# Reworked tail of the expert accumulation and the final transpose-back: expert 7 joins the pooled sum, and the last matmuls are grouped per output half

A Trainium2 kernel in raw Bass, reviewed for correctness before it was run.

## The reference

~~~python
import numpy as np
import jax
import jax.numpy as jnp
def _softmax(x, axis=-1):
    return jax.nn.softmax(x, axis=axis)
def _gelu(x):
    return jax.nn.gelu(x, approximate=True)
def _silu(x):
    return jax.nn.silu(x)
def _sigmoid(x):
    return jax.nn.sigmoid(x)
def _layernorm(x, axis=-1, eps=1e-05):
    m = jnp.mean(x, axis=axis, keepdims=True)
    v = jnp.var(x, axis=axis, keepdims=True)
    return (x - m) / jnp.sqrt(v + eps)
def _scatter_add(tgt, idx, src, axis=0):
    return tgt.at[idx].add(src)
def _segment_sum(src, seg, n):
    return jax.ops.segment_sum(src, seg, n)
kernel_name = 'mk_decoder_preln_d1_seqx_r8_90b70a'
def setup_inputs(seed: int=0):
    np.random.seed(seed)
    _w = jnp.asarray
    def _rec_inputs():
        import jax
        import jax.numpy as jnp
        _rk = jax.random.key(seed)
        x = -0.0003929 + 0.9999 * jax.random.normal(jax.random.fold_in(_rk, 1), (8, 56, 128), jnp.float32)
        _lenS = 56 - jax.random.randint(jax.random.fold_in(_rk, 7), (8,), 0, max(1, 56 // 4) + 1, jnp.int32)
        _lenS2 = 1500 - jax.random.randint(jax.random.fold_in(_rk, 8), (8,), 0, max(1, 1500 // 4) + 1, jnp.int32)
        _ctx_1024P = jax.random.normal(jax.random.fold_in(_rk, 11), (8, 16, 128), jnp.float32)
        _ctx_1024c = jax.random.dirichlet(jax.random.fold_in(_rk, 511), 0.3 * jnp.ones((16,), jnp.float32), (8, 1500))
        _ctx_1024t = jnp.einsum('bsk,bkd->bsd', _ctx_1024c, _ctx_1024P)
        _ctx_1024t = _ctx_1024t * jax.lax.rsqrt(jnp.mean(jnp.square(_ctx_1024t)) + 1e-12) * 0.953939
        ctx_1024 = 2.81802e-05 + 1.00001 * (_ctx_1024t + 0.3 * jax.random.normal(jax.random.fold_in(_rk, 611), (8, 1500, 128), jnp.float32))
        return (x, ctx_1024)
    x, ctx_1024 = _rec_inputs()
    def _L0_attn_setup():
        import jax, jax.numpy as jnp
        import numpy as np
        N_EMBD = 128
        N_HEAD = 16
        HEAD_DIM = N_EMBD // N_HEAD
        KV_RANK = 32
        Q_RANK = 64
        ROPE_DIM = 32
        B, T = (2, 256)
        EPS = 1e-06
        def _rope_tables(T, dim):
            inv_freq = 1.0 / 10000.0 ** (np.arange(0, dim, 2, dtype=np.float32) / dim)
            t = np.arange(T, dtype=np.float32)
            freqs = np.outer(t, inv_freq)
            emb = np.concatenate([freqs, freqs], -1)
            return (jnp.asarray(np.cos(emb)), jnp.asarray(np.sin(emb)))
        def _apply_rope(x, cos, sin):
            d2 = x.shape[-1] // 2
            x1, x2 = (x[..., :d2], x[..., d2:])
            rot = jnp.concatenate([-x2, x1], axis=-1)
            return x * cos[None, None, :, :] + rot * sin[None, None, :, :]
        key = jax.random.key(seed)
        ks = jax.random.split(key, 10)
        def w(k, fan_in, fan_out):
            return jax.random.normal(k, (fan_in, fan_out), dtype=jnp.float32) * fan_in ** (-0.5)
        return {'x': jax.random.normal(ks[0], (B, T, N_EMBD), dtype=jnp.float32), 'W_kv': w(ks[1], N_EMBD, KV_RANK), 'g_kv': jnp.ones((KV_RANK,), dtype=jnp.float32), 'W_kdec': w(ks[2], KV_RANK, N_HEAD * HEAD_DIM), 'W_vdec': w(ks[3], KV_RANK, N_HEAD * HEAD_DIM), 'W_q': w(ks[4], N_EMBD, Q_RANK), 'W_qdec': w(ks[5], Q_RANK, N_HEAD * HEAD_DIM), 'W_krope': w(ks[6], N_EMBD, N_HEAD * ROPE_DIM), 'W_qrope': w(ks[7], Q_RANK, N_HEAD * ROPE_DIM), 'W_o': w(ks[8], N_HEAD * HEAD_DIM, N_EMBD)}
    _L0_attn_all = _L0_attn_setup()
    _L0_attn_in = {k: v for k, v in _L0_attn_all.items() if k in ('W_kv', 'g_kv', 'W_kdec', 'W_vdec', 'W_q', 'W_qdec', 'W_krope', 'W_qrope', 'W_o')}
    del _L0_attn_all
    def _L0_xattn_setup():
        import jax, jax.numpy as jnp
        import numpy as np
        import math
        B, L, D = (4, 512, 128)
        M = 32
        EPS = 1e-06
        key = jax.random.key(seed)
        kq, kk, kv, kp = jax.random.split(key, 4)
        Q = jax.random.normal(kq, (B, L, D), dtype=jnp.float32)
        K = jax.random.normal(kk, (B, L, D), dtype=jnp.float32)
        V = jax.random.normal(kv, (B, L, D), dtype=jnp.float32)
        projection = jax.random.normal(kp, (M, D), dtype=jnp.float32)
        return {'Q': Q, 'K': K, 'V': V, 'projection': projection}
    _L0_xattn_all = _L0_xattn_setup()
    _L0_xattn_in = {k: v for k, v in _L0_xattn_all.items() if k in ('projection',)}
    del _L0_xattn_all
    def _L0_ffn_setup():
        import jax, jax.numpy as jnp
        import numpy as np
        B, T, D, H, E, TOPK = (2, 256, 128, 512, 8, 2)
        def sq_relu(x):
            return jnp.square(jax.nn.relu(x))
        key = jax.random.key(seed)
        ks = jax.random.split(key, 6)
        s = 0.02
        return {'x': jax.random.normal(ks[0], (B, T, D), dtype=jnp.float32), 'W_router': jax.random.normal(ks[1], (D, E), dtype=jnp.float32) * s, 'W_up': jax.random.normal(ks[2], (E, D, H), dtype=jnp.float32) * s, 'W_down': jax.random.normal(ks[3], (E, H, D), dtype=jnp.float32) * s, 'W_sh_up': jax.random.normal(ks[4], (D, H), dtype=jnp.float32) * s, 'W_sh_down': jax.random.normal(ks[5], (H, D), dtype=jnp.float32) * s}
    _L0_ffn_all = _L0_ffn_setup()
    _L0_ffn_in = {k: v for k, v in _L0_ffn_all.items() if k in ('W_router', 'W_up', 'W_down', 'W_sh_up', 'W_sh_down')}
    del _L0_ffn_all
    return {'x': x, 'ctx_1024': ctx_1024, 'L0_attn_W_kv': _L0_attn_in['W_kv'], 'L0_attn_g_kv': _L0_attn_in['g_kv'], 'L0_attn_W_kdec': _L0_attn_in['W_kdec'], 'L0_attn_W_vdec': _L0_attn_in['W_vdec'], 'L0_attn_W_q': _L0_attn_in['W_q'], 'L0_attn_W_qdec': _L0_attn_in['W_qdec'], 'L0_attn_W_krope': _L0_attn_in['W_krope'], 'L0_attn_W_qrope': _L0_attn_in['W_qrope'], 'L0_attn_W_o': _L0_attn_in['W_o'], 'L0_xattn_projection': _L0_xattn_in['projection'], 'L0_ffn_W_router': _L0_ffn_in['W_router'], 'L0_ffn_W_up': _L0_ffn_in['W_up'], 'L0_ffn_W_down': _L0_ffn_in['W_down'], 'L0_ffn_W_sh_up': _L0_ffn_in['W_sh_up'], 'L0_ffn_W_sh_down': _L0_ffn_in['W_sh_down']}
def reference(x, ctx_1024, L0_attn_W_kv, L0_attn_g_kv, L0_attn_W_kdec, L0_attn_W_vdec, L0_attn_W_q, L0_attn_W_qdec, L0_attn_W_krope, L0_attn_W_qrope, L0_attn_W_o, L0_xattn_projection, L0_ffn_W_router, L0_ffn_W_up, L0_ffn_W_down, L0_ffn_W_sh_up, L0_ffn_W_sh_down):
    import jax
    import jax.numpy as jnp
    def _L0_attn_ref(x, W_kv, g_kv, W_kdec, W_vdec, W_q, W_qdec, W_krope, W_qrope, W_o):
        import jax, jax.numpy as jnp
        import numpy as np
        N_EMBD = 128
        N_HEAD = 16
        HEAD_DIM = N_EMBD // N_HEAD
        KV_RANK = 32
        Q_RANK = 64
        ROPE_DIM = 32
        B, T = (2, 256)
        EPS = 1e-06
        def _rope_tables(T, dim):
            inv_freq = 1.0 / 10000.0 ** (np.arange(0, dim, 2, dtype=np.float32) / dim)
            t = np.arange(T, dtype=np.float32)
            freqs = np.outer(t, inv_freq)
            emb = np.concatenate([freqs, freqs], -1)
            return (jnp.asarray(np.cos(emb)), jnp.asarray(np.sin(emb)))
        def _apply_rope(x, cos, sin):
            d2 = x.shape[-1] // 2
            x1, x2 = (x[..., :d2], x[..., d2:])
            rot = jnp.concatenate([-x2, x1], axis=-1)
            return x * cos[None, None, :, :] + rot * sin[None, None, :, :]
        Bx, Tx, C = x.shape
        kv_c = x @ W_kv
        kv_c = kv_c * jax.lax.rsqrt(jnp.mean(kv_c * kv_c, axis=-1, keepdims=True) + EPS) * g_kv
        q_c = x @ W_q
        def heads(y, d):
            return y.reshape(Bx, Tx, N_HEAD, d).transpose(0, 2, 1, 3)
        k_content = heads(kv_c @ W_kdec, HEAD_DIM)
        v = heads(kv_c @ W_vdec, HEAD_DIM)
        q_content = heads(q_c @ W_qdec, HEAD_DIM)
        k_rope = heads(x @ W_krope, ROPE_DIM)
        q_rope = heads(q_c @ W_qrope, ROPE_DIM)
        cos, sin = _rope_tables(Tx, ROPE_DIM)
        q_rope = _apply_rope(q_rope, cos, sin)
        k_rope = _apply_rope(k_rope, cos, sin)
        q = jnp.concatenate([q_content, q_rope], axis=-1)
        k = jnp.concatenate([k_content, k_rope], axis=-1)
        scale = 1.0 / jnp.sqrt(jnp.float32(q.shape[-1]))
        scores = jnp.einsum('bhqd,bhkd->bhqk', q, k) * scale
        causal = jnp.tril(jnp.ones((Tx, Tx), dtype=bool))
        scores = jnp.where(causal[None, None], scores, jnp.float32(-jnp.inf))
        attn = jax.nn.softmax(scores, axis=-1)
        out = jnp.einsum('bhqk,bhkd->bhqd', attn, v)
        out = out.transpose(0, 2, 1, 3).reshape(Bx, Tx, N_HEAD * HEAD_DIM)
        return out @ W_o
    def _L0_xattn_ref(Q, K, V, projection):
        import jax, jax.numpy as jnp
        import numpy as np
        import math
        B, L, D = (4, 512, 128)
        M = 32
        EPS = 1e-06
        d_model = Q.shape[-1]
        m = projection.shape[0]
        inv_sqrt_d = 1.0 / math.sqrt(d_model)
        rf_q = jnp.exp(jnp.einsum('bld,md->blm', Q * inv_sqrt_d, projection)) / math.sqrt(m)
        rf_k = jnp.exp(jnp.einsum('bld,md->blm', K * inv_sqrt_d, projection))
        KV = jnp.einsum('blm,bld->bmd', rf_k, V)
        Z = jnp.sum(rf_k, axis=1)
        out = jnp.einsum('blm,bmd->bld', rf_q, KV)
        normalizer = jnp.einsum('blm,bm->bl', rf_q, Z) + EPS
        return out / normalizer[..., None]
    def _L0_ffn_ref(x, W_router, W_up, W_down, W_sh_up, W_sh_down):
        import jax, jax.numpy as jnp
        import numpy as np
        B, T, D, H, E, TOPK = (2, 256, 128, 512, 8, 2)
        def sq_relu(x):
            return jnp.square(jax.nn.relu(x))
        Bb, Tt, Dd = x.shape
        x_flat = x.reshape(-1, Dd)
        N = x_flat.shape[0]
        logits = x_flat @ W_router
        probs = jax.nn.sigmoid(logits)
        topk_probs, topk_idx = jax.lax.top_k(probs, TOPK)
        topk_probs = topk_probs / (jnp.sum(topk_probs, axis=-1, keepdims=True) + 1e-06)
        combine = jnp.zeros((N, E), dtype=x.dtype).at[jnp.arange(N)[:, None], topk_idx].add(topk_probs)
        out = sq_relu(x_flat @ W_sh_up) @ W_sh_down
        for e in range(E):
            h = sq_relu(x_flat @ W_up[e])
            out = out + combine[:, e:e + 1] * (h @ W_down[e])
        return out.reshape(Bb, Tt, Dd)
    x = x + _L0_attn_ref(_layernorm(x, axis=-1), L0_attn_W_kv, L0_attn_g_kv, L0_attn_W_kdec, L0_attn_W_vdec, L0_attn_W_q, L0_attn_W_qdec, L0_attn_W_krope, L0_attn_W_qrope, L0_attn_W_o)
    x = x + _L0_xattn_ref(_layernorm(x, axis=-1), ctx_1024, ctx_1024, L0_xattn_projection)
    x = x + _L0_ffn_ref(_layernorm(x, axis=-1), L0_ffn_W_router, L0_ffn_W_up, L0_ffn_W_down, L0_ffn_W_sh_up, L0_ffn_W_sh_down)
    return x
_drawn_inputs = setup_inputs
def setup_inputs(seed=0):
    import zlib
    import numpy as np
    out = dict(_drawn_inputs(seed))
    spreads = {'L0_attn_g_kv': (1.0, 0.2)}
    factors = {'L0_ffn_W_router': 3.853,
     'L0_ffn_W_up': 3.716,
     'L0_ffn_W_down': 3.391,
     'L0_ffn_W_sh_up': 3.259,
     'L0_ffn_W_sh_down': 2.92}
    for name, (base, spread) in spreads.items():
        noise = np.random.default_rng([zlib.crc32(name.encode()), seed]).standard_normal(out[name].shape)
        drawn = base * np.exp(spread * noise) if base else spread * noise
        out[name] = jnp.asarray(drawn.astype(out[name].dtype))
    for name, factor in factors.items():
        out[name] = (out[name] * factor).astype(out[name].dtype)
    return out
~~~

## The kernel before

This version passed the check below.

Parts that the change does not touch are left out, as marked.

~~~python
from contextlib import ExitStack
import concourse.bass as bass
from concourse import mybir
import numpy as np
F32 = mybir.dt.float32
F32R = mybir.dt.float32r
U32 = mybir.dt.uint32
ALU = mybir.AluOpType
ACT = mybir.ActivationFunctionType
AX_X = mybir.AxisListType.X
B, T, D = 8, 56, 128
H, HD, RD = 16, 8, 32
KVR, QR = 32, 64
L, M = 1500, 32
E, HID = 8, 512
LN_EPS, RMS_EPS, XN_EPS, TOPK_EPS = 1e-5, 1e-6, 1e-6, 1e-6
SLOT = 64
PAIRS = B // 2
QK = HD + RD
HP = H // 2
VW = HD + 1
NT = B * T
GR = 4
CT = -(-L // 128)
GL = CT * 32
CW = D + 2
RING = 2
CHUNKS = HID // 128
NCH = (E + 1) * CHUNKS
PIECE = 6
NPC = NCH // PIECE
PPP = 2 * NPC // PAIRS
AHEAD = 3
DONE = (B - 2) * T
LATE = 3
LATE_AT = (3, 11, 19)
WARM = 3
WARM_KV, WARM_KT = 4, 2
WARM_RFQ, WARM_Y3 = 2, 2
NEG = -3.0e38
W128 = dict(xpad=PAIRS * 128, ident=128, wkv=KVR, wq=QR, proj=M, krope=H * RD, wo=D, router=E, mask=T, cos=RD, sin=RD, iota=E)
COL = {}
for _k, _n in W128.items():
    COL[_k] = (sum(v for v in list(W128.values())[:len(COL)]), _n)
N_X = W128["xpad"]
N_A = N_X + sum(W128[k] for k in ("ident", "wkv", "wq", "proj"))
N_W = sum(W128.values())
def decoder_layer(nc, pack128, wqcat, pack32, ctx_nat, ctx_tr, w_up, w_down, share, out):
    with ExitStack() as stack:
        def sb(name, shape, dt=F32):
            return stack.enter_context(nc.sbuf_tensor(name, shape, dt))
        def sem(name):
            return stack.enter_context(nc.semaphore(name))
# ... lines 54 to 60 left out
        wraw = sb("wraw", [128, 2, PIECE, 128])
        wuh, wul = sb("wuh", [128, NCH, 128], F32R), sb("wul", [128, NCH, 128], F32R)
        wdh, wdl = sb("wdh", [128, NCH, 128], F32R), sb("wdl", [128, NCH, 128], F32R)
        stats = sb("stats", [128, 3, PAIRS, 6])
        mv = sb("mv", [128, 3, PAIRS, 2])
        vpe = sb("vpe", [128, 3, PAIRS])
        rstd = sb("rstd", [128, 3, PAIRS])
        mhalf = sb("mhalf", [128, PAIRS])
        y1 = sb("y1", [128, PAIRS, 128])
        yT = sb("yT", [128, PAIRS, 128])
        qcT = sb("qcT", [QR, PAIRS, 128])
        kvss = sb("kvss", [128, PAIRS])
        kvms = sb("kvms", [128, PAIRS])
        kvrs = sb("kvrs", [128, PAIRS])
        kvnT = sb("kvnT", [KVR, PAIRS, 128])
        vv = sb("vv", [128, B, HP, 2 * VW])
        rt = [sb(f"rt{i}", [128, H, RD]) for i in range(2)]
        qtok = sb("qtok", [128, H, SLOT])
        ktok = sb("ktok", [128, H, SLOT])
        qT = sb("qT", [128, HP, 128])
        kT = sb("kT", [128, HP, 128])
        sm = sb("sm", [128, 2, HP, T])
        mx = sb("mx", [128, 2, HP])
        pr = sb("pr", [128, HP, 2, SLOT])
        pT = sb("pT", [128, HP, 128])
        rs = sb("rs", [128, H])
        at = sb("at", [128, H, HD])
        atT = sb("atT", [128, 128])
        x1 = sb("x1", [128, PAIRS, 128])
        y2 = sb("y2", [128, 128])
        y2T = sb("y2T", [128, 128])
        rfq = sb("rfq", [M, 128])
        rf = sb("rf", [128, GL])
        rft = sb("rft", [128, CT, M])
        rfs = sb("rfs", [128, CT, 2, M], F32R)
        kvlh = sb("kvlh", [2 * M, 2 * CW])
        kvs = sb("kvs", [M, B, D + 1])
        den = sb("den", [128, 2])
        x2 = sb("x2", [128, PAIRS, 128])
        y3 = sb("y3", [128, 128])
        y3T = sb("y3T", [128, PAIRS, 128])
        y3h, y3l = sb("y3h", [128, PAIRS, 128], F32R), sb("y3l", [128, PAIRS, 128], F32R)
        gate = sb("gate", [128, 3, PAIRS, E])
        top = sb("top", [128, PAIRS, 8])
        topi = sb("topi", [128, PAIRS, 8], U32)
        topf = sb("topf", [128, PAIRS, 2])
        tden = sb("tden", [128, 3, PAIRS])
        sel = sb("sel", [128, 5, PAIRS, E])
        RA = stack.enter_context(nc.psum_tensor("RA", [128, 2, 512], F32))
        RB = stack.enter_context(nc.psum_tensor("RB", [128, 2, 512], F32))
        M0 = stack.enter_context(nc.psum_tensor("M0", [128, 512], F32))
        X0 = stack.enter_context(nc.psum_tensor("X0", [128, 512], F32))
        C0 = stack.enter_context(nc.psum_tensor("C0", [128, 512], F32))
        K0 = stack.enter_context(nc.psum_tensor("K0", [128, 512], F32))
        cb = craw[:, 0:E * NT].rearrange("p (e t) -> p e t", e=E)
        hf = craw[:, E * NT:(E + 4) * NT].rearrange("p (k t) -> p k t", k=4)
        hh, hl = (ctxs[:, k * 4 * NT:(k + 1) * 4 * NT].rearrange("p (k t) -> p k t", k=4) for k in range(2))
        rl = [a[:, :, :].rearrange("p h d -> p (h d)")[:, 0:NT] for a in rt]
        ot = qT[:, :, :].rearrange("p j t -> p (j t)")[:, 0:2 * NT].rearrange("p (k t) -> p k t", k=2)
        cT = kT[0:E, 0:4, :]
        acc = kT[:, 4:8, :].rearrange("p q (i t) -> p (q i) t", i=2)
        accv = acc[:, :, 0:T]
        ends = [pr[:, 4 * k:4 * k + 4, :, :].rearrange("p j o t -> p (j o) t") for k in range(2)]
        fin = y1
        kvt, kvsq, kvn = (x1[:, k, :].rearrange("p (q d) -> p q d", q=PAIRS) for k in range(3))
        kvl, kvh = kvlh[0:M, :], kvlh[M:2 * M, :]
        ctxn = craw[:, RING * GR * GL:].rearrange("p (r d) -> p r d", r=RING)
        ctxtv = craw[:, 0:RING * GR * GL].rearrange("p (r g t) -> p r g t", r=RING, g=GR)
        ctxsv = ctxs[:, :].rearrange("p (r j k d) -> p r j k d", r=2, j=CT, k=2)
        ubank = [RA[:, 0, :], RA[:, 1, :], RB[:, 0, :], RB[:, 1, :], M0[:, :]]
        UB = len(ubank)
        obank = [C0[:, :], K0[:, :]]
        fbank = [a[:, 0:256].rearrange("p (q d) -> p q d", q=2) for a in (X0, M0)]
        def on_pool(c):
            return c % 8 in (1, 3, 7) and c < NCH - 2
        def nth(c):
            return c + AHEAD
        def piece(n):
            return n if n < AHEAD else n - AHEAD
        def span(n):
            return slice(0, DONE) if n < AHEAD else slice(DONE, NT) if piece(n) < AHEAD else slice(0, NT)
        def low_count(n):
            return sum(on_pool(piece(k)) == on_pool(piece(n)) for k in range(n + 1))
        def wait_low(engine, n):
            engine.wait_ge(S["hlp"] if on_pool(piece(n)) else S["hlv"], low_count(n))
        def tiles(b):
            return ctxn[:, b % RING, :].rearrange("p (j d) -> p j d", j=CT)
        def col(name):
            a, n = COL[name]
            return pk[:, a:a + n]
        ident = col("ident")
        xin = col("xpad").rearrange("p (q d) -> p q d", q=PAIRS)
        s_x, s_inA, s_inB, s_out = sem("s_x"), sem("s_inA"), sem("s_inB"), sem("s_out")
        s_share = sem("s_share")
        s_cb = [sem("s_cb0"), sem("s_cb1")]
        s_cn = [sem(f"s_cn{i}") for i in range(RING)]
        s_ct = [sem(f"s_ct{i}") for i in range(RING)]
        s_w = [sem("s_w0"), sem("s_w1")]
        names = """pads ln_stat ln_mean ln_eps ln_pow y1 yT qc kvtok kvcp kvsq kvss kvms kvpow kvn kvtp kvnT v vv
            pq pk rq rk qadd kadd qtp ktp qT kT sc idm smx sub prb ptp pT pv rsum atn atp atT wo x1 y2 y2tp y2T
            rfqp rfq xo den drec x2 y3 y3tp y3T y3l cs rf rft fh rfs ch cl ck kvl kvh kvs wh wl lg en one prbs topv topx topf dsum drc selc cmb
            cmtp cT up rl h hh hlv hlp dn ot acc0 accp ftp fin""".split()
        S = {n: sem("s_" + n) for n in names}
        block = stack.enter_context(nc.Block())
        @block.sync
        def _(sp):
            sp.dma_start(pk[:, 0:N_X], pack128[:, 0:N_X]).then_inc(s_x, 16)
            sp.dma_start(pk[:, N_X:N_A], pack128[:, N_X:N_A]).then_inc(s_inA, 16)
            def context_t(b):
                if b >= RING:
                    sp.wait_ge(S["cs"], b - RING + 1)
                sp.dma_start(ctxtv[:, b % RING, :, :], ctx_tr[b]).then_inc(s_ct[b % RING], 16)
            def context_n(b):
                if b >= RING:
                    sp.wait_ge(S["cl"], b - RING + 1)
                sp.dma_start(ctxn[:, b % RING, :], ctx_nat[b]).then_inc(s_cn[b % RING], 16)
            def weights(k):
                if k >= 2:
                    sp.wait_ge(S["wl"], k - 1)
# ... lines 180 to 198 left out
            for e in range(E):
                sp.dma_start(cb[:, e, :], share[e:e + 1, :, :].rearrange("e b t -> e (b t)").broadcast_to([128, NT])).then_inc(s_cb[e > 1], 16)
            weights(k)
            for k in range(2):
# ... lines 203 to 206 left out
        def _(pe):
# ... lines 208 to 314 left out
            for p in range(PAIRS):
# ... lines 316 to 334 left out
                for o in range(2):
                    r = slice(64 * o, 64 * o + SLOT)
                    for j in range(HP):
                        if o == 0 and j % (HP // 2) == 0:
                            pe.wait_ge(S["kT"], 2 * p + 1 + j // (HP // 2))
                        for i in range(2):
# ... lines 341 to 359 left out
                for j in range(HP):
                    mm = pe.transpose(RB[:, j // 4, (j % 4) * 128:(j % 4 + 1) * 128],
                                      pr[:, j, :, :].rearrange("p o t -> p (o t)"), ident)
                    if j % (HP // 2) == HP // 2 - 1:
                        mm.then_inc(S["ptp"], 1)
# ... lines 365 to 385 left out
            attn_out(PAIRS - 1)
            def product_high(bank, wh, wl, xh, first):
                pe.matmul(bank, wh, xh, start=first, stop=False)
                pe.matmul(bank, wl, xh, start=False, stop=False)
            def product_low(bank, wh, xl, last):
                return pe.matmul(bank, wh, xl, start=False, stop=last)
            def tokens(a, b0, b1):
                return a.rearrange("p q (i t) -> p (q i) t", i=2)[:, b0:b1, 0:T]
# ... lines 394 to 398 left out
                return product_low(ubank[c % UB][:, b0 * T:b1 * T], wuh[:, c, :], tokens(y3l[:, :, :], b0, b1), True)
            def up(c):
                if c >= UB:
                    pe.wait_ge(S["h"], nth(c - UB) + 1)
                up_high(c, 0, B)
                up_low(c, 0, B).then_inc(S["up"], 1)
            def router(p):
                return pe.matmul(M0[:, p * E:(p + 1) * E], y3T[:, p, :], col("router"), start=True, stop=True)
            def down(n):
                c, t = piece(n), span(n)
                e, j = divmod(c, CHUNKS)
                if j == 0 and e >= 2:
                    pe.wait_ge(S["acc0"], 1) if e == 2 else pe.wait_ge(S["ot"], e - 2)
                if c % PIECE == 0:
                    pe.wait_ge(S["wl"], NPC + c // PIECE + 1)
                pe.wait_ge(S["hh"], n + 1)
                bank = obank[e % 2][:, t]
                last = j == CHUNKS - 1
                product_high(bank, wdh[:, c, :], wdl[:, c, :], hh[:, c % 4, t], j == 0 and n != nth(0))
                wait_low(pe, n)
                mm = product_low(bank, wdh[:, c, :], hl[:, c % 4, t], last)
                if n >= AHEAD:
                    mm.then_inc(S["dn"], 1)
            p, done = PAIRS - 1, B - 2
            for c in range(4):
                up_high(c, 0, done)
            pe.wait_ge(S["y3l"], p)
            for c in range(4):
                mm = up_low(c, 0, done)
                if c < AHEAD:
                    mm.then_inc(S["up"], 1)
            y2_transpose(p)
            for q in range(p):
                router(q)
            query_features(p)
            pe.wait_ge(S["kvs"], B)
            keep_warm(WARM_RFQ)
            cross_out(p)
            for n in range(AHEAD - 1):
                down(n)
            keep_warm(WARM_Y3)
            y3_transpose(p)
            down(AHEAD - 1)
            pe.wait_ge(S["y3T"], 2 * PAIRS)
            router(p).then_inc(S["lg"], 1)
            for c in range(4):
                up_high(c, done, B)
                if c == 0:
                    pe.wait_ge(S["y3l"], PAIRS)
                up_low(c, done, B).then_inc(S["up"], 1)
            pe.wait_ge(S["en"], 1)
            up(4)
            def back(p, src, first=False, last=False):
                return pe.matmul(fbank[p // 2][:, p % 2, :], src[:, 2 * p:2 * p + 2, :].rearrange("p b t -> p (b t)"), ident,
                                 start=first, stop=last)
            for c in range(NCH):
                if c == NCH - 1:
                    pe.wait_ge(S["h"], nth(c) + 1)
                    pe.wait_ge(S["accp"], E - 2)
                    for p in range(PAIRS):
                        back(p, acc, first=(p % 2 == 0))
                down(nth(c))
                if c + UB < NCH:
                    up(c + UB)
                if c == 3:
                    pe.wait_ge(S["cmb"], 1)
                    for p in range(PAIRS):
                        mm = pe.transpose(X0[0:E, p * 128:(p + 1) * 128], sel[:, 4, p, :], ident)
                    mm.then_inc(S["cmtp"], 1)
            pe.wait_ge(S["ot"], E - 1)
            for p in range(PAIRS):
                back(p, ends[0])
            for p in range(PAIRS):
                pe.wait_ge(S["ot"], E + p // 2)
                mm = back(p, ends[1], last=(p % 2 == 1))
                mm.then_inc(S["ftp"], 1)
        @block.scalar
        def _(act):
            def copy(dst, src, after, n, done, scale=1.0):
                act.wait_ge(S[after], n)
                act.activation(dst, src, ACT.Copy, scale=scale).then_inc(S[done], 1)
            def flat(a):
                return a.rearrange("p a b -> p (a b)")
            def ctx_exp(b):
                act.wait_ge(S["cs"], b + 1)
                if b >= 1:
                    act.wait_ge(S["rft"], b)
                act.activation(rf[:, :], C0[:, 0:GL], ACT.Exp,
                               scale=float(D) ** -0.5).then_inc(S["rf"], 1)
            def ctx_low(b):
                if b >= 1:
                    act.wait_ge(S["kvs"], b)
                copy(kvl[:, :], K0[M:2 * M, 0:2 * CW], "ck", b + 1, "kvl")
            def ctx_high(b):
                act.wait_ge(s_cn[b % RING], 16 * (b // RING + 1))
                if b >= 2:
                    act.wait_ge(S["ck"], b - 1)
                act.activation(ctxsv[:, b % 2, :, 0, :], tiles(b), ACT.Copy).then_inc(S["ch"], 1)
            def weights_high(k):
                act.wait_ge(s_w[k % 2], 16 * (k // 2 + 1))
                j = k % NPC
                act.activation((wuh if k < NPC else wdh)[:, j * PIECE:(j + 1) * PIECE, :], wraw[:, k % 2, :, :],
                               ACT.Copy).then_inc(S["wh"], 1)
            def y3_copies(p):
                copy(y3T[:, p, :], X0[:, 0:128], "y3tp", p + 1, "y3T")
                copy(y3h[:, p, :], X0[:, 0:128], "y3tp", p + 1, "y3T")
            def query_exp(p):
                act.wait_ge(S["rfqp"], p + 1)
                if p >= 1:
                    act.wait_ge(S["xo"], p)
                act.activation(rfq[:, :], X0[0:M, 128:256], ACT.Exp, scale=float(D) ** -0.5).then_inc(S["rfq"], 1)
            copy(flat(yT[:, :, :]), M0[:, :], "yT", 1, "qc")
            ctx_exp(0)
            copy(flat(qcT[:, :, :]), RA[0:QR, 0, :], "kvtok", 2, "kvnT")
            act.wait_ge(s_inB, 48)
            copy(flat(kvnT[:, :, :]), M0[0:KVR, :], "kvtp", 1, "kvnT", scale=p32[:, 256:257])
            def turned_queries(p):
                if p >= 1:
                    act.wait_ge(S["sc"], 2 * p)
                copy(flat(qT[:, :, :]), flat(RA[:, :, :]), "qtp", p + 1, "qT")
            ctx_high(0)
            def half(dst, g, after, p, done):
                copy(flat(dst[:, g * HP // 2:(g + 1) * HP // 2, :]), RB[:, g, :], after, 2 * p + g + 1, done)
            def probabilities(p, o):
                if o == 0:
                    act.wait_ge(S["pads"], 2)
                    if p >= 1:
                        act.wait_ge(S["ptp"], 2 * p)
                act.wait_ge(S["sub"], 2 * p + o + 1)
                act.activation(pr[:, :, o, 0:T], sm[:, o, :, :], ACT.Exp, scale=float(QK) ** -0.5).then_inc(S["prb"], 1)
            turned_queries(0)
            for p in range(PAIRS):
# ... lines 531 to 585 left out
            y3_copies(p)
            relu(nth(0))
            act.wait_ge(S["lg"], 1)
            act.activation(gate[:, 0, :, :], M0[:, 0:PAIRS * E].rearrange("p (q e) -> p q e", q=PAIRS), ACT.Exp,
                           scale=-1.0).then_inc(S["en"], 1)
            for c in range(1, NCH):
                relu(nth(c))
                hidden_high(nth(c - 1))
                if c in LATE_AT:
                    weights_high(2 * NPC - LATE + LATE_AT.index(c))
                if c == 6:
                    copy(flat(cT[:, :, :]), X0[0:E, :], "cmtp", 1, "cT")
            hidden_high(nth(NCH - 1))
        @block.gpsimd
        def _(pool):
            pool.memset(mhalf[:, :], -0.5)
            pool.memset(vv[:, :, :, :], 0.0).then_inc(S["pads"], 1)
            pool.memset(qtok[:, :, QK:SLOT], 0.0)
            pool.memset(ktok[:, :, QK:SLOT], 0.0)
            pool.memset(pr[:, :, :, T:SLOT], 0.0).then_inc(S["pads"], 1)
            def power(dst, src, after, n, done):
                pool.wait_ge(S[after], n)
                pool.tensor_tensor(dst, src, mhalf[:, 0:src.shape[1]], ALU.pow).then_inc(S[done], 1)
            pool.wait_ge(S["pads"], 2)
            power(rstd[:, 0, :], vpe[:, 0, :], "ln_eps", 1, "ln_pow")
            power(kvrs[:, :], kvms[:, :], "kvms", 1, "kvpow")
            def low(dst, src, high, done):
                pool.tensor_tensor(dst, src, high.bitcast(F32), ALU.subtract).then_inc(S[done], 1)
            def ctx_lows(b):
                pool.wait_ge(S["ch"], b + 1)
                low(ctxsv[:, b % 2, :, 1, :], tiles(b), ctxsv[:, b % 2, :, 0, :], "cl")
            def weights_low(k):
                pool.wait_ge(S["wh"], k + 1)
                h, l = (wuh, wul) if k < NPC else (wdh, wdl)
                j = k % NPC
                low(l[:, j * PIECE:(j + 1) * PIECE, :], wraw[:, k % 2, :, :], h[:, j * PIECE:(j + 1) * PIECE, :], "wl")
            def ln_power(k, p):
                power(rstd[:, k, p:p + 1], vpe[:, k, p:p + 1], "ln_eps", 2 * p + k + 1, "ln_pow")
            ctx_lows(0)
            for p in range(PAIRS):
                if p >= 1:
                    ln_power(1, p - 1)
                ctx_lows(2 * p + 1)
                if p < PAIRS - 1:
                    weights_low(PPP * p)
                    weights_low(PPP * p + 1)
                if p >= 1:
                    ln_power(2, p - 1)
                if p < PAIRS - 1:
                    ctx_lows(2 * p + 2)
                    weights_low(PPP * p + 2)
            def hidden_low(n):
                c, t = piece(n), span(n)
                if not on_pool(c):
                    return
                pool.wait_ge(S["hh"], n + 1)
                if c >= 4:
                    pool.wait_ge(S["dn"], c - 3)
                low(hl[:, c % 4, t], hf[:, c % 4, t], hh[:, c % 4, t], "hlp")
            ln_power(1, PAIRS - 1)
            for n in range(AHEAD):
                hidden_low(n)
            ln_power(2, PAIRS - 1)
            def add_expert(e):
                pool.wait_ge(S["ot"], e)
                if e == 1:
                    pool.wait_ge(S["acc0"], 1)
                else:
                    pool.wait_ge(S["accp"], e - 1)
                pool.tensor_tensor(accv, accv, ot[:, e % 2, :].rearrange("p (b t) -> p b t", b=B),
                                   ALU.add).then_inc(S["accp"], 1)
            for c in range(NCH):
                hidden_low(nth(c))
                if c % CHUNKS == CHUNKS - 1 and 3 * CHUNKS - 1 <= c < NCH - 1:
                    add_expert(c // CHUNKS - 1)
                if c in LATE_AT:
                    weights_low(2 * NPC - LATE + LATE_AT.index(c))
        @block.vector
        def _(v):
            count = {}
            def step(ins, name):
                ins.then_inc(S[name], 1)
                count[name] = count.get(name, 0) + 1
            def own(name):
                v.wait_ge(S[name], count[name])
            def bcast(a, shape):
                return a.unsqueeze(len(a.shape)).broadcast_to(shape)
            def high(dst, src):
                return v.tensor_copy(dst, src)
            def low(dst, src, h):
                return v.tensor_tensor(dst, src, h.bitcast(F32), ALU.subtract)
            def features_turned(b):
                v.wait_ge(S["rf"], b + 1)
                if b >= 1:
                    own("rfs")
                step(v.transpose(rft[:, :, :].rearrange("p j m -> p (j m)"), rf[:, :]), "rft")
            def features_high(b):
                if b >= 1:
                    v.wait_ge(S["ck"], b)
                own("rft")
                step(high(rfs[:, :, 0, :], rft[:, :, :]), "fh")
            def features_low(b):
                own("fh")
                step(low(rfs[:, :, 1, :], rft[:, :, :], rfs[:, :, 0, :]), "rfs")
            def ctx_total_features(b):
                v.wait_ge(S["kvl"], b + 1)
                step(v.tensor_tensor(kvh[:, :], K0[0:M, 0:2 * CW], kvl[:, :], ALU.add), "kvh")
            def ctx_total(b):
                own("kvh")
                step(v.tensor_tensor(kvs[:, b, :], kvh[:, 0:D + 1], kvh[:, CW:CW + D + 1], ALU.add), "kvs")
            def y3_low(p):
                v.wait_ge(S["y3T"], 2 * p + 2)
                step(low(y3l[:, p, :], y3T[:, p, :], y3h[:, p, :]), "y3l")
            def ln_stats(x, k, p):
                step(v.bn_stats(stats[:, k, p, :], x), "ln_stat")
            def ln_mean(k, p):
                own("ln_stat")
                step(v.bn_aggr(mv[:, k, p, :], stats[:, k, p, :]), "ln_mean")
            def ln_eps(k, p0, p1):
                own("ln_mean")
                step(v.tensor_scalar(vpe[:, k, p0:p1], mv[:, k, p0:p1, 1], LN_EPS, None, ALU.add), "ln_eps")
            def ln_apply(dst, x, k, p):
                return v.tensor_scalar(dst, x, mv[:, k, p, 0:1], rstd[:, k, p:p + 1], ALU.subtract, ALU.mult)
            v.wait_ge(s_x, 16)
            for p in range(PAIRS):
                ln_stats(xin[:, p, :], 0, p)
            for p in range(PAIRS):
                ln_mean(0, p)
            ln_eps(0, 0, PAIRS)
            v.wait_ge(S["ln_pow"], 1)
# ... lines 716 to 721 left out
            own("kvcp")
            step(v.tensor_tensor(kvsq[:, :, :], kvt[:, :, :], kvt[:, :, :], ALU.mult), "kvsq")
            own("kvsq")
            step(v.tensor_reduce(kvss[:, :], kvsq[:, :, :], AX_X, ALU.add), "kvss")
            own("kvss")
            step(v.tensor_scalar(kvms[:, :], kvss[:, :], 1.0 / KVR, RMS_EPS, ALU.mult, ALU.add), "kvms")
            v.wait_ge(S["kvpow"], 1)
            step(v.tensor_tensor(kvn[:, :, :], kvt[:, :, :], bcast(kvrs[:, :], [128, PAIRS, KVR]), ALU.mult), "kvn")
            v.wait_ge(S["pads"], 2)
            v.memset(vv[0:64, :, :, HD:HD + 1], 1.0)
# ... lines 732 to 739 left out
            def times_cos(region):
                v.tensor_tensor(cosed, heads(region)[:, :, :, HD:QK], table("cos", 0, RD, c4), ALU.mult)
            def times_sin(region, k, done):
                a, b = (0, 16) if k == 0 else (16, 0)
                step(v.tensor_tensor(sined[:, :, :, a:a + 16], heads(region)[:, :, :, HD + b:HD + b + 16],
                                     table("sin", a, a + 16, half), ALU.mult), done)
            def content(region, tok, done):
                th = tok[:, :, :].rearrange("p (g h) d -> p g h d", g=2)
                step(v.tensor_copy(th[:, :, :, 0:HD], heads(region)[:, :, :, 0:HD]), done)
            def query_sum():
# ... lines 750 to 754 left out
            def attn_norm(p):
# ... lines 756 to 758 left out
                step(v.tensor_tensor(at[:, :, :], M0[:, 0:HP * 2 * VW].rearrange("p (h d) -> p h d", h=H)[:, :, 0:HD],
                                     bcast(rs[:, :], [128, H, HD]), ALU.mult), "atn")
            def residual1(p):
                v.wait_ge(S["wo"], p + 1)
# ... lines 763 to 777 left out
            def residual2(p):
                own("drec")
                step(v.scalar_tensor_tensor(out=x2[:, p, :], in0=X0[:, 256:256 + D], scalar=den[:, 1:2], in1=x1[:, p, :],
                                            op0=ALU.mult, op1=ALU.add), "x2")
            def stats2(p):
                own("x2")
# ... lines 784 to 797 left out
            for p in range(PAIRS):
# ... lines 799 to 837 left out
                for o in range(2):
# ... lines 839 to 842 left out
                    step(v.tensor_tensor(sm[:, o, :, :], scores, bcast(mx[:, o, :], wide), ALU.subtract), "sub")
                    if o == 0 and p >= 1:
                        norm2(p - 1)
                features_turned(2 * p + 1)
# ... lines 847 to 871 left out
                if p >= 2:
                    y3_low(p - 2)
                if p >= 1:
                    ln_mean(2, p - 1)
                    ln_eps(2, p - 1, p)
            def hidden(n):
                c, t = piece(n), span(n)
                v.wait_ge(S["rl"], n + 1)
                if c >= 4:
                    v.wait_ge(S["hh"], nth(c - 4) + 1)
                    wait_low(v, nth(c - 4))
                step(v.scalar_tensor_tensor(out=hf[:, c % 4, t], in0=ubank[c % UB][:, t], scalar=0.0, in1=rl[n % 2][:, t],
                                            op0=ALU.max, op1=ALU.mult), "h")
            def hidden_low(n):
                c, t = piece(n), span(n)
                if on_pool(c):
                    return
                v.wait_ge(S["hh"], n + 1)
                if c >= 4:
                    v.wait_ge(S["dn"], c - 3)
                step(low(hl[:, c % 4, t], hf[:, c % 4, t], hh[:, c % 4, t]), "hlv")
            p = PAIRS - 1
            norm3(p - 1)
            attn_sums(p)
            attn_norm(p)
            residual1(p)
            stats1(p)
            ln_mean(1, p)
            ln_eps(1, p, p + 1)
            y3_low(p - 1)
            norm2(p)
            ctx_total_features(2 * p + 1)
            ctx_total(2 * p + 1)
            hidden(0)
            hidden(1)
            hidden_low(0)
            cross_sums(p)
            cross_recip()
            residual2(p)
            stats2(p)
            ln_mean(2, p)
            ln_eps(2, p, p + 1)
            for n in range(2, AHEAD):
                hidden(n)
            norm3(p)
            for n in range(2, AHEAD):
                hidden_low(n)
            y3_low(p)
            def tok(a):
                return a.rearrange("p (b t) -> p b t", b=B)
            def expert_out(e):
                v.wait_ge(S["dn"], CHUNKS * (e + 1))
                if e == 0:
                    step(v.tensor_copy(accv, tok(obank[0][:, 0:NT])), "acc0")
                    return
                v.wait_ge(s_cb[e > 2], 16 * (2 if e <= 2 else E - 2))
                if e == E - 1:
                    step(v.tensor_tensor(ends[0][:, :, 0:T], tok(obank[e % 2][:, 0:NT]), tok(cb[:, e - 1, :]), ALU.mult), "ot")
                    return
                if e == E:
                    for k in range(2):
                        b = slice(k * B // 2, (k + 1) * B // 2)
                        step(v.tensor_tensor(ends[1][:, b, 0:T], tok(obank[e % 2][:, 0:NT])[:, b, :], tok(cb[:, e - 1, :])[:, b, :],
                                             ALU.mult), "ot")
                    return
                if e >= 3:
                    v.wait_ge(S["accp"], e - 2)
                step(v.tensor_tensor(ot[:, e % 2, :], obank[e % 2][:, 0:NT], cb[:, e - 1, :], ALU.mult), "ot")
            shape = [128, PAIRS, E]
            def choose_probs():
                v.memset(acc[:, :, T:SLOT], 0.0)
                v.wait_ge(S["en"], 1)
                step(v.tensor_scalar(gate[:, 1, :, :], gate[:, 0, :, :], 1.0, None, ALU.add), "one")
                own("one")
                step(v.reciprocal(gate[:, 2, :, :], gate[:, 1, :, :]), "prbs")
            def choose_top():
                own("prbs")
                for p in range(PAIRS):
                    step(v.max(top[:, p, :], gate[:, 2, p, :]), "topv")
                own("topv")
                for p in range(PAIRS):
                    step(v.max_index(topi[:, p, :], top[:, p, :], gate[:, 2, p, :]), "topx")
            def choose_share():
                own("topx")
                step(v.tensor_copy(topf[:, :, :], topi[:, :, 0:2]), "topf")
                step(v.tensor_tensor(tden[:, 0, :], top[:, :, 0], top[:, :, 1], ALU.add), "dsum")
                own("dsum")
                step(v.tensor_scalar(tden[:, 1, :], tden[:, 0, :], TOPK_EPS, None, ALU.add), "dsum")
                own("dsum")
                step(v.reciprocal(tden[:, 2, :], tden[:, 1, :]), "drc")
                own("topf")
                iota = col("iota").unsqueeze(1).broadcast_to(shape)
                for k in range(2):
                    step(v.tensor_tensor(sel[:, k, :, :], iota, bcast(topf[:, :, k], shape), ALU.is_equal), "selc")
            def choose_weights():
                own("selc")
                for k in range(2):
                    step(v.tensor_tensor(sel[:, 2 + k, :, :], sel[:, k, :, :], bcast(top[:, :, k], shape), ALU.mult), "selc")
                own("selc")
                step(v.tensor_tensor(sel[:, 0, :, :], sel[:, 2, :, :], sel[:, 3, :, :], ALU.add), "selc")
                own("selc")
                own("drc")
                step(v.tensor_tensor(sel[:, 4, :, :], sel[:, 0, :, :], bcast(tden[:, 2, :], shape), ALU.mult), "cmb")
            for c in range(NCH):
                hidden(nth(c))
                if c >= 1:
                    hidden_low(nth(c - 1))
                if 1 <= c <= 4:
                    (choose_probs, choose_top, choose_share, choose_weights)[c - 1]()
                if c % CHUNKS == CHUNKS - 1 and c > CHUNKS:
                    expert_out(c // CHUNKS - 1)
            hidden_low(nth(NCH - 1))
            expert_out(E)
            for k in range(2):
                v.wait_ge(S["ftp"], 2 * k + 2)
                step(v.tensor_tensor(fin[:, 2 * k:2 * k + 2, :], fbank[k],
                                     x2[:, 2 * k:2 * k + 2, :], ALU.add), "fin")
def _constants():
    mask = np.zeros((2, SLOT, T), np.float32)
# ... lines 991 to 996 left out
    return {
        "ident": np.eye(128, dtype=np.float32), "mask": mask.reshape(128, T), "cos": cos.reshape(128, RD),
        "sin": sin.reshape(128, RD), "iota": np.tile(np.arange(E, dtype=np.float32), (128, 1)),
    }
def kernel(x, ctx_1024, L0_attn_W_kv, L0_attn_g_kv, L0_attn_W_kdec, L0_attn_W_vdec, L0_attn_W_q, L0_attn_W_qdec,
# ... lines 1002 to 1020 left out
    ctx_tr = c[:, :, :D].transpose(0, 2, 1).reshape(B, D, GR, GL)
    up = np.concatenate([a["L0_ffn_W_sh_up"][None], a["L0_ffn_W_up"]], 0).reshape(E + 1, D, CHUNKS, 128)
    down = np.concatenate([a["L0_ffn_W_sh_down"][None], a["L0_ffn_W_down"]], 0).reshape(NCH, 128, D)
    arrays = {
        "pack128": pack128, "wqcat": wqcat.reshape(QR, H * QK), "pack32": pack32, "ctx_nat": ctx_nat, "ctx_tr": ctx_tr,
        "w_up": up.transpose(1, 0, 2, 3).reshape(D, NCH, 128), "w_down": down.transpose(1, 0, 2),
    }
    arrays = {k: np.ascontiguousarray(v) for k, v in arrays.items()}
    nc = _bacc.Bacc("TRN2", target_bir_lowering=False, num_devices=1)
    args = [nc.dram_tensor(k, v.shape, mybir.dt.from_np(v.dtype), kind="ExternalInput").ap() for k, v in arrays.items()]
    out = nc.dram_tensor("out", (128, PAIRS, D), F32, kind="ExternalOutput").ap()
    share = nc.dram_tensor("share", (E, B, T), F32, kind="Internal").ap()
# ... lines 1033 to 1036 left out
~~~

## The change

The last routed experts were brought back to token layout from three sources: the running sum `acc` and two product buffers in `ends`. This version lets GpSimd add expert 7 into `acc` as it does the earlier experts, so only expert 8 needs a separate buffer, `end`. TensorE then transposes and sums two sources instead of three. It finishes the bank for pairs 0 and 1 before it starts pairs 2 and 3, so that VectorE can add the residual to the first half while the second is still being built.

~~~diff
--- before.py
+++ after.py
@@ -119,9 +119,9 @@
         ot = qT[:, :, :].rearrange("p j t -> p (j t)")[:, 0:2 * NT].rearrange("p (k t) -> p k t", k=2)
         cT = kT[0:E, 0:4, :]
         acc = kT[:, 4:8, :].rearrange("p q (i t) -> p (q i) t", i=2)
         accv = acc[:, :, 0:T]
-        ends = [pr[:, 4 * k:4 * k + 4, :, :].rearrange("p j o t -> p (j o) t") for k in range(2)]
+        end = pr[:, 0:4, :, :].rearrange("p j o t -> p (j o) t")
         fin = y1
         kvt, kvsq, kvn = (x1[:, k, :].rearrange("p (q d) -> p q d", q=PAIRS) for k in range(3))
         kvl, kvh = kvlh[0:M, :], kvlh[M:2 * M, :]
         ctxn = craw[:, RING * GR * GL:].rearrange("p (r d) -> p r d", r=RING)
@@ -451,27 +451,24 @@
             def back(p, src, first=False, last=False):
                 return pe.matmul(fbank[p // 2][:, p % 2, :], src[:, 2 * p:2 * p + 2, :].rearrange("p b t -> p (b t)"), ident,
                                  start=first, stop=last)
             for c in range(NCH):
-                if c == NCH - 1:
-                    pe.wait_ge(S["h"], nth(c) + 1)
-                    pe.wait_ge(S["accp"], E - 2)
-                    for p in range(PAIRS):
-                        back(p, acc, first=(p % 2 == 0))
                 down(nth(c))
                 if c + UB < NCH:
                     up(c + UB)
                 if c == 3:
                     pe.wait_ge(S["cmb"], 1)
                     for p in range(PAIRS):
                         mm = pe.transpose(X0[0:E, p * 128:(p + 1) * 128], sel[:, 4, p, :], ident)
                     mm.then_inc(S["cmtp"], 1)
-            pe.wait_ge(S["ot"], E - 1)
-            for p in range(PAIRS):
-                back(p, ends[0])
-            for p in range(PAIRS):
-                pe.wait_ge(S["ot"], E + p // 2)
-                mm = back(p, ends[1], last=(p % 2 == 1))
+            pe.wait_ge(S["accp"], E - 1)
+            for k in range(2):
+                pair = (2 * k, 2 * k + 1)
+                for p in pair:
+                    back(p, acc, first=(p == pair[0]))
+                pe.wait_ge(S["ot"], E + k)
+                for p in pair:
+                    mm = back(p, end, last=(p == pair[1]))
                 mm.then_inc(S["ftp"], 1)
         @block.scalar
         def _(act):
             def copy(dst, src, after, n, done, scale=1.0):
@@ -655,9 +652,9 @@
                 pool.tensor_tensor(accv, accv, ot[:, e % 2, :].rearrange("p (b t) -> p b t", b=B),
                                    ALU.add).then_inc(S["accp"], 1)
             for c in range(NCH):
                 hidden_low(nth(c))
-                if c % CHUNKS == CHUNKS - 1 and 3 * CHUNKS - 1 <= c < NCH - 1:
+                if c % CHUNKS == CHUNKS - 1 and c >= 3 * CHUNKS - 1:
                     add_expert(c // CHUNKS - 1)
                 if c in LATE_AT:
                     weights_low(2 * NPC - LATE + LATE_AT.index(c))
         @block.vector
@@ -924,15 +921,12 @@
                 if e == 0:
                     step(v.tensor_copy(accv, tok(obank[0][:, 0:NT])), "acc0")
                     return
                 v.wait_ge(s_cb[e > 2], 16 * (2 if e <= 2 else E - 2))
-                if e == E - 1:
-                    step(v.tensor_tensor(ends[0][:, :, 0:T], tok(obank[e % 2][:, 0:NT]), tok(cb[:, e - 1, :]), ALU.mult), "ot")
-                    return
                 if e == E:
                     for k in range(2):
                         b = slice(k * B // 2, (k + 1) * B // 2)
-                        step(v.tensor_tensor(ends[1][:, b, 0:T], tok(obank[e % 2][:, 0:NT])[:, b, :], tok(cb[:, e - 1, :])[:, b, :],
+                        step(v.tensor_tensor(end[:, b, 0:T], tok(obank[e % 2][:, 0:NT])[:, b, :], tok(cb[:, e - 1, :])[:, b, :],
                                              ALU.mult), "ot")
                     return
                 if e >= 3:
                     v.wait_ge(S["accp"], e - 2)
~~~

## The check

The check is the build for the chip, then a run in the instruction-level simulator with its race detector on. The run must end, and the outputs must be finite and agree with the reference within bounds. The ways it can end:

A. it passes
B. a data race: two accesses to the same memory (SBUF, PSUM or DRAM) that nothing orders, a PSUM bank conflict among them
C. a semaphore race: a wait that different increments can meet, or an increment or clear that is not ordered with a wait and can change what the wait sees
D. deadlock or hang: instructions wait on each other for ever, whether the build finds the cycle, the simulator stops, or the run times out
E. NaN or inf turns up in an output or on the way
F. wrong values: finite, but they differ from the reference by more than the check allows
G. a read of memory that was never written or still holds another tile's data, or an access out of bounds
H. the build refuses the kernel: no space, an operand or instruction that the hardware rules do not allow, or a check of the builder such as low-precision accumulation
I. the chip stops the program with an error

## The review, before the run

**`ftp`, TensorE to VectorE (least trusted).** In the old tail, `mm.then_inc(S["ftp"], 1)` stood inside `for p in range(PAIRS)`, which gave four increments. In the new tail the same line sits at the level of `for k in range(2)`, after the inner `for p in pair:` has ended. Only the last `mm` of each pair increments, so `ftp` goes 0, 1, 2 and stops.

The consumer is outside every hunk: `v.wait_ge(S["ftp"], 2 * k + 2)`. It still asks for 2 at k=0 and 4 at k=1.
- At k=0, VectorE passes once `ftp` is 2, when both halves are complete. That is later than intended but correct, and it writes `fin[:, 0:2]`.
- At k=1 it waits for 4. TensorE has no instruction left and no other visible line increments `ftp`, so VectorE waits for ever.

`fin` stops at 1, so the second half of the output is never produced. Waits of `k + 1`, or an increment on every `mm`, would match.

**`accp` and `ot` counts.** The Pool condition `c >= 3 * CHUNKS - 1` fires at c = 11, 15, ..., 35. That is `add_expert(1)` to `add_expert(7)`, so `accp` ends at 7, matching `pe.wait_ge(S["accp"], E - 1)`. VectorE now takes e=7 through the general path, so `ot` is 7 after it and 8 and 9 after the two halves of e=8. TensorE waits for `E + k`, which is 8 and 9. Both match.

**The `ot` buffer.** Expert 7 writes slot 1, last used by expert 5. `v.wait_ge(S["accp"], e - 2)` asks for 5, so Pool has finished reading that slot. Safe.

**`obank`.** Expert 8 writes bank 0 after `pe.wait_ge(S["ot"], e - 2)`, which is 6, so expert 6 has been read out. Expert 7 is read from bank 1 while TensorE fills bank 0. Safe.

**`fbank` reuse of X0 and M0.** The explicit `pe.wait_ge(S["h"], nth(c) + 1)` is gone. M0 is `ubank[4]`, last filled for c=34. Before `back` runs, the last `down` has waited for `hh` = 39, which follows every `relu` and `hidden` read. The `accp` wait also descends from `ot` 7, which VectorE issues after `hidden(38)`. X0's `cT` copy is far earlier on ScalarE. Safe.

**Written bits.** Each bank gets one start, on `p == pair[0]`. The second pair's columns find cleared bits and are overwritten. The `end` matmuls then accumulate. This is the rule for two groups in one bank in the Trainium skill's "PSUM — Partial Sum Buffer" page, and the flags per bank are unchanged.

**`end` and `acc` contents.** `end` is `pr[:, 0:4]` viewed as 8 by 64. Its columns from T to SLOT were zeroed by Pool, and the matching columns of `acc` by `choose_probs`. Half k writes batches 4k to 4k+3, exactly what pairs 2k and 2k+1 read. No unwritten or out-of-range read.

**Wait cycles before the tail.** Pool's last add needs `ot` 7. VectorE produces that from `dn` 32 and `accp` 5, and neither depends on the tail. No cycle there.

**Numerics.** Expert 7 is now summed by GpSimd in fp32 instead of in PSUM, which is negligible.

Every ordering in the change holds. The failure is a count: two increments against a wait for four.

A 2%, B 1%, C 1%, D 94%, E 0.3%, F 0.7%, G 0.4%, H 0.4%, I 0.2%.

Forecast: D.

## The result

The version deadlocked.

~~~text
DeadlockException: Deadlock detected!
simulate(): machine quiescent with 6 timeline(s) still parked — deadlock:
  core 0 I-121: parked on SemWait { wait: SyncWait { sync_type: semaphore, id: 206, ant_name: Some("s_fin"), wait_mode: sem_ge_imm, wait_value: Some(2), wait_reg: None }, receive_overhead_ns: 0 }
  core 0 I-2394: parked on SemWait { wait: SyncWait { sync_type: semaphore, id: 205, ant_name: Some("s_ftp"), wait_mode: sem_ge_imm, wait_value: Some(4), wait_reg: None }, receive_overhead_ns: 7 }
  core 0 I-2399: parked on DeviceAcquire { device: Engine { engine: DVE, component: WAIT_STAGE }, role: OTHER, parts: DeviceParts { mask: 65535, mode: 0 } }
  core 0 I-2401: parked on SemWait { wait: SyncWait { sync_type: semaphore, id: 97, ant_name: Some("barrier_Pool_Activation_PE_DVE_SP_release"), wait_mode: sem_ge_imm, wait_value: Some(1), wait_reg: None }, receive_overhead_ns: 4 }
  core 0 I-2403: parked on SemWait { wait: SyncWait { sync_type: semaphore, id: 97, ant_name: Some("barrier_Pool_Activation_PE_DVE_SP_release"), wait_mode: sem_ge_imm, wait_value: Some(1), wait_reg: None }, receive_overhead_ns: 12 }
  core 0 I-2409: parked on SemWait { wait: SyncWait { sync_type: semaphore, id: 96, ant_name: Some("barrier_Pool_Activation_PE_DVE_SP_gather"), wait_mode: sem_ge_imm, wait_value: Some(4), wait_reg: None }, receive_overhead_ns: 8 }
  Core 0: DVE is stuck at I-2394 (TensorTensor, kernel.py:981): s_ftp (Sem205) is 2 and must be >= 4. Everything found on this core that adds to it has run; PE I-1166 (Matmult, kernel.py:452) is the last in program order.
  Core 0: SP is stuck at I-121 (DMACopy, kernel.py:204): s_fin (Sem206) is 1 and must be >= 2. DVE I-2394 (TensorTensor, kernel.py:981) would add 1, but DVE is stuck at it.
  Core 0: PE is stuck at I-2403 (EventSemaphore, just after kernel.py:452): barrier_Pool_Activation_PE_DVE_SP_release (Sem97) is 0 and must be >= 1. PL I-2410 (EventSemaphore) would add 4, but comes 1 instruction after I-2409, where PL is stuck.
  Core 0: ACT is stuck at I-2401 (EventSemaphore, just after kernel.py:569): barrier_Pool_Activation_PE_DVE_SP_release (Sem97) is 0 and must be >= 1. PL I-2410 (EventSemaphore) would add 4, but comes 1 instruction after I-2409, where PL is stuck.
  Core 0: PL is stuck at I-2409 (EventSemaphore, just after kernel.py:652): barrier_Pool_Activation_PE_DVE_SP_gather (Sem96) is 2 and must be >= 4. DVE I-2404 (Drain, just after kernel.py:981) would add 1, but comes 2 instructions after I-2394, where DVE is stuck; 1 more instruction would add to it.
~~~

## The repair

A later version passed the same check. Against the failing version:

~~~diff
--- before.py
+++ after.py
@@ -971,19 +971,19 @@
                 if c >= 1:
                     hidden_low(nth(c - 1))
                 if 1 <= c <= 4:
                     (choose_probs, choose_top, choose_share, choose_weights)[c - 1]()
                 if c % CHUNKS == CHUNKS - 1 and c > CHUNKS:
                     expert_out(c // CHUNKS - 1)
             hidden_low(nth(NCH - 1))
             expert_out(E)
             for k in range(2):
-                v.wait_ge(S["ftp"], 2 * k + 2)
+                v.wait_ge(S["ftp"], k + 1)
                 step(v.tensor_tensor(fin[:, 2 * k:2 * k + 2, :], fbank[k],
                                      x2[:, 2 * k:2 * k + 2, :], ALU.add), "fin")
 def _constants():
     mask = np.zeros((2, SLOT, T), np.float32)
     mask[:, :T] = np.where(np.tril(np.ones((T, T), bool)), 0.0, NEG)
     inv_freq = 1.0 / 10000.0 ** (np.arange(0, RD, 2, dtype=np.float32) / RD)
     freqs = np.outer(np.arange(T, dtype=np.float32), inv_freq)
     cos, sin = np.zeros((2, SLOT, RD), np.float32), np.zeros((2, SLOT, RD), np.float32)
     cos[:, :T] = np.cos(np.concatenate([freqs, freqs], -1))
~~~

## Why

The fault is a mismatch between two lines in different engine blocks, neither of which was edited: only the loops around the first one changed. In the old tail, TensorE ran `mm.then_inc(S["ftp"], 1)` inside `for p in range(PAIRS):`. With `PAIRS` at 4, `ftp` counted finished pairs: 1, 2, 3, 4. VectorE's final loop was written for that unit: `v.wait_ge(S["ftp"], 2 * k + 2)` asks for 2, pairs 0 and 1, and then for 4, all pairs.

The new tail keeps the increment line, even its indentation, but the loop over pairs no longer encloses it. It now follows `for p in pair:` in the body of `for k in range(2):`. `ftp` therefore counts halves: 1 after pairs 0 and 1, 2 after pairs 2 and 3. The VectorE wait stayed at `2 * k + 2`.

In code order, TensorE's two increments are the last signals of its block. VectorE's waits come after `expert_out(E)`, at the end of its own block.
- VectorE's k=0 wait for 2 is met only by TensorE's second increment, so it passes after both halves are done. The `step` that follows raises `fin` to 1.
- VectorE's k=1 wait asks for 4. TensorE has nothing left that adds to `ftp`.

This is not a cycle. The engine that should have signalled has already finished, and the count simply falls short. The tool gives these numbers: `s_ftp (Sem205) is 2 and must be >= 4. Everything found on this core that adds to it has run`.

The tool's other four `is stuck` lines follow from that wait. The DMACopy on SP needs `s_fin` at 2 and finds 1, because the second add is the stuck VectorE instruction. TensorE and ScalarE have reached the closing barrier and wait for its release. That release comes from GpSimd, which is still gathering: it has 2 of 4, and one missing arrival is VectorE's Drain, which comes after the stuck instruction. The tool does not name the other missing arrival.

The repair changes one line, to `v.wait_ge(S["ftp"], k + 1)`. The waits become 1 and 2, exactly what TensorE produces. It cures the fault and does not merely silence it. At `ftp` 1 the last accumulating matmul into `fbank[0]` is the one that carried the increment, so the half VectorE reads is complete.

The lower threshold also lets VectorE read the first half while TensorE builds the second. That is safe because `fbank` puts the halves in different PSUM banks, `X0` and `M0`, and the repaired version passed with the race detector on.

No other line needed repair. `end`, the wider Pool condition, the `accp` wait of `E - 1` and the per-half start and stop flags are the same in the passing version.

Putting the increment back on every `mm` inside the second `for p in pair:` loop, with the old wait, would also balance the counts. That form was not run. The evidence does not show whether the regrouped tail is faster than the old one.

## On a chip

A chip would be expected to hang too: VectorE would wait on a semaphore that no remaining instruction raises, and the execute would end at the runtime's timeout. This rests on the counts in the code and on the Trainium skill's "Debugging Trainium Hangs" page, which lists an unsatisfiable set of semaphore waits as a cause of kernel hangs; no chip run is shown.

## The review in hindsight

The review was right in letter and mechanism. The deciding step was to re-count `ftp` after the change, "goes 0, 1, 2 and stops", and then to look up its consumer, which it noted "is outside every hunk". It predicted that VectorE would pass k=0 late, that `fin` would stop at 1, and that the k=1 wait for 4 would never be met. The tool printed exactly those values: `s_ftp` at 2 against 4, and `s_fin` at 1 against 2.

Its first suggested cure, waits of `k + 1`, is the repair that passed. The places it closed as safe, such as `accp` at 7, `ot` at 8 and 9, the slot and bank reuse and the written bits, were left as they were in the passing version, so that run bears them out.

No real flaw shows. It did not check that the lower thresholds stay safe once VectorE reads one half while TensorE writes the other. The line that sets `fbank` to `X0` and `M0` settles that.

## What to carry to other kernels

When a loop around a semaphore increment is regrouped, count the increments again and then read every wait on that semaphore, including those in other engine blocks that the diff does not touch. An increment line that the diff leaves unchanged, at the same indentation, can still change its unit when the loops around it change, here from pairs to halves. A first wait that still passes proves little: the k=0 wait for 2 was met late, and only the second wait showed the shortfall. When a threshold is lowered to match, check that the lower count still covers all the data the waiter reads, and that the newly allowed overlap does not touch the same memory or PSUM bank.
